# A change to a kernel

A Trainium2 kernel in raw Bass. Each change is traced through the code before it is run; then its result is given, and at the end why.

## The inputs

From the reference program:

~~~python
kernel_name = 'mk_conv_seq_d1_conv_nhwc256_r4_55cb96'
_drawn_inputs = setup_inputs
def setup_inputs(seed: int=0):
    np.random.seed(seed)
    _w = jnp.asarray
    def _rec_inputs():
        import jax
        import jax.numpy as jnp
        _gk = jax.random.key(seed)
        x = 7.22e-05 + 1 * jax.random.normal(jax.random.fold_in(_gk, 1), (8, 16, 16, 64), jnp.float32)
        return x
    x = _rec_inputs()
    def _L0_conv_setup():
        import jax, jax.numpy as jnp
        import numpy as np
        def _l2n(v, eps=1e-12):
            return v / (jnp.linalg.norm(v) + eps)
        def _sn(W, u):
            v = _l2n(W.T @ u)
            u_new = _l2n(W @ v)
            v = jax.lax.stop_gradient(v)
            u_new = jax.lax.stop_gradient(u_new)
            sigma = u_new @ (W @ v)
            return W / sigma
        def _conv1x1(x, W, b, u):
            return jnp.einsum('bhwc,cd->bhwd', x, _sn(W, u)) + b
        key = jax.random.key(seed)
        ks = jax.random.split(key, 14)
        B, H, W, C = (8, 16, 16, 64)
        Cq = C // 8
        s = lambda fan_in: 1.0 / np.sqrt(fan_in)
        return {'x': jax.random.normal(ks[0], (B, H, W, C), jnp.float32), 'Wf': jax.random.normal(ks[1], (C, Cq), jnp.float32) * s(C), 'bf': jnp.zeros((Cq,), jnp.float32), 'uf': jax.random.normal(ks[2], (C,), jnp.float32), 'Wg': jax.random.normal(ks[3], (C, Cq), jnp.float32) * s(C), 'bg': jnp.zeros((Cq,), jnp.float32), 'ug': jax.random.normal(ks[4], (C,), jnp.float32), 'Wh': jax.random.normal(ks[5], (C, C), jnp.float32) * s(C), 'bh': jnp.zeros((C,), jnp.float32), 'uh': jax.random.normal(ks[6], (C,), jnp.float32), 'Wc': jax.random.normal(ks[7], (C, C), jnp.float32) * s(C), 'bc': jnp.zeros((C,), jnp.float32), 'uc': jax.random.normal(ks[8], (C,), jnp.float32), 'gamma': jnp.float32(0.7)}
    _L0_conv_all = _L0_conv_setup()
    _L0_conv_in = {k: v for k, v in _L0_conv_all.items() if k in ('Wf', 'bf', 'uf', 'Wg', 'bg', 'ug', 'Wh', 'bh', 'uh', 'Wc', 'bc', 'uc', 'gamma')}
    del _L0_conv_all
    return {'x': x, 'L0_conv_Wf': _L0_conv_in['Wf'], 'L0_conv_bf': _L0_conv_in['bf'], 'L0_conv_uf': _L0_conv_in['uf'], 'L0_conv_Wg': _L0_conv_in['Wg'], 'L0_conv_bg': _L0_conv_in['bg'], 'L0_conv_ug': _L0_conv_in['ug'], 'L0_conv_Wh': _L0_conv_in['Wh'], 'L0_conv_bh': _L0_conv_in['bh'], 'L0_conv_uh': _L0_conv_in['uh'], 'L0_conv_Wc': _L0_conv_in['Wc'], 'L0_conv_bc': _L0_conv_in['bc'], 'L0_conv_uc': _L0_conv_in['uc'], 'L0_conv_gamma': _L0_conv_in['gamma']}
def setup_inputs(seed=0):
    import zlib
    import numpy as np
    out = dict(_drawn_inputs(seed))
    spreads = {'L0_conv_bf': (0.0, 0.8),
     'L0_conv_bg': (0.0, 0.369),
     'L0_conv_bh': (0.0, 0.1),
     'L0_conv_bc': (0.0, 0.1)}
    factors = {'L0_conv_uh': 3.383, 'L0_conv_uc': 3.322}
    for name, (base, spread) in spreads.items():
        noise = np.random.default_rng([zlib.crc32(name.encode()), seed]).standard_normal(out[name].shape)
        drawn = base * np.exp(spread * noise) if base else spread * noise
        out[name] = jnp.asarray(drawn.astype(out[name].dtype))
    for name, factor in factors.items():
        out[name] = (out[name] * factor).astype(out[name].dtype)
    return out
~~~

## The kernel

This version passes the check below.

~~~python
from contextlib import ExitStack
import numpy as np
import concourse.bass as bass
from concourse import mybir
P = 128
B, N, C, D = 8, 256, 64, 8
CHUNKS = 2
SETS = B // CHUNKS
PAIRS = SETS // 2
J = N // P
ROWS = P // SETS
BLOCKS = ROWS // D
V1 = C + 1
EPS = 1e-12
F32 = mybir.dt.float32
F32R = mybir.dt.float32r
ALU = mybir.AluOpType
ACT = mybir.ActivationFunctionType
AX_X = mybir.AxisListType.X
COLS = {}
_at = 0
for _name, _n in (("w_fg", D), ("w_hc", C), ("u_fg", 1), ("u_hc", 1), ("norm_rhs", 8), ("half", 2),
                  ("bias_g", 1), ("bias_f", 1), ("neg_level_g", 1), ("neg_level_f", 1), ("gamma", 1), ("b_h", 1),
                  ("w_g", 2 * ROWS), ("w_f", 2 * ROWS), ("w_hT", P), ("b_c", C)):
    COLS[_name] = (_at, _at + _n)
    _at += _n
NCONST = _at
def attention(nc, xt, x, consts, out):
    x_tok = x.rearrange("(s c) (p j) f -> c p s (j f)", c=CHUNKS, j=J)
    out_tok = out.rearrange("(s c) (p j) f -> c p s (j f)", c=CHUNKS, j=J)
    with ExitStack() as ctx:
        def sb(name, shape, dt=F32):
            return ctx.enter_context(nc.sbuf_tensor(name, shape, dt))
        def bank(name):
            return ctx.enter_context(nc.psum_tensor(name, [P, 512], F32))
        def sem(name):
            return ctx.enter_context(nc.semaphore(name))
        cst = sb("cst", [P, NCONST])
        x_t = sb("x_t", [P, CHUNKS, PAIRS, N])
        x_sb = sb("x_sb", [P, CHUNKS, SETS, J, C])
        y = sb("y", [P, 2])
        junk = sb("junk", [P, D + C])
        norm_rhs = sb("norm_rhs", [P, 2, 4])
        norms = sb("norms", [P, 2, 4])
        root = sb("root", [P, 8])
        recip_root = sb("recip_root", [P, 8])
        newton = sb("newton", [P, 8])
        newton2 = sb("newton2", [P, 8])
        r_y = sb("r_y", [P, 2, 2])
        r_w = sb("r_w", [P, 2, 2])
        r_w1 = sb("r_w1", [P, 2, 2])
        inv_sigma = sb("inv_sigma", [P, 2, 2])
        v_scale = sb("v_scale", [P, 1])
        bias_row = sb("bias_row", [P, C])
        bias_out = sb("bias_out", [P, C])
        w_v = sb("w_v", [P, 2, C])
        gf = sb("gf", [P, CHUNKS, 2, N])
        gf_hi = sb("gf_hi", [P, CHUNKS, 2, N], F32R)
        g_op = sb("g_op", [P, CHUNKS, N], F32R)
        f_lv = sb("f_lv", [P, CHUNKS, N], F32R)
        f_op = sb("f_op", [P, SETS, CHUNKS, N], F32R)
        ident = sb("ident", [P, P])
        neg_ones = sb("neg_ones", [P, P], F32R)
        v_sb = sb("v_sb", [P, CHUNKS, PAIRS, J, 2, V1])
        row_max = sb("row_max", [P, B, J])
        max_diag = sb("max_diag", [P, 2, J, P], F32R)
        p_t = sb("p_t", [P, 2, J, N])
        r_sum = sb("r_sum", [P, B, J])
        o_sb = sb("o_sb", [P, B, J, C])
        warm = sb("warm", [P, 512], mybir.dt.bfloat16)
        dummy = sb("act_warm", [P, 1])
        ps_norm = bank("ps_norm")
        ps_gf = [bank("ps_gf0"), bank("ps_gf1")]
        ps_s = [bank("ps_s0"), bank("ps_s1")]
        ps_st = [bank("ps_st0"), bank("ps_st1")]
        ps_v = bank("ps_v")
        def const(name, lo=0, hi=P):
            a, b = COLS[name]
            return cst[lo:hi, a:b]
        consts_in = sem("consts_in")
        xt_in = [sem("xt_in0"), sem("xt_in1")]
        x_in = [sem("x_in0"), sem("x_in1")]
        warm_set = sem("warm_set")
        zeros_set = sem("zeros_set")
        ident_zero = sem("ident_zero")
        ident_set = sem("ident_set")
        ones_set = sem("ones_set")
        t_ready = sem("t_ready")
        y_ready = sem("y_ready")
        norm_rhs_ready = sem("norm_rhs_ready")
        norms_ready = sem("norms_ready")
        roots_ready = sem("roots_ready")
        sigma_step = sem("sigma_step")
        sigma_ready = sem("sigma_ready")
        v_scale_ready = sem("v_scale_ready")
        bias_step = sem("bias_step")
        bias_ready = sem("bias_ready")
        x_bias_ready = sem("x_bias_ready")
        wv_ready = sem("wv_ready")
        wv_copied = sem("wv_copied")
        gf_ready = sem("gf_ready")
        gf_copied = sem("gf_copied")
        hi_ready = sem("hi_ready")
        g_ready = sem("g_ready")
        f_level_ready = sem("f_level_ready")
        f_ready = sem("f_ready")
        v_ready = sem("v_ready")
        v_copied = sem("v_copied")
        scores_ready = sem("scores_ready")
        max_ready = sem("max_ready")
        diag_ready = sem("diag_ready")
        scores_t_ready = sem("scores_t_ready")
        probs_ready = sem("probs_ready")
        out_ready = sem("out_ready")
        recip_ready = sem("recip_ready")
        scaled = sem("scaled")
        summed = sem("summed")
        stored = sem("stored")
        block = ctx.enter_context(nc.Block())
        def values(ps):
            return ps[:, :].rearrange("p (a j e f) -> p a j e f", a=PAIRS, j=J, e=2)
        squares = ps_norm[:, 256:264]
        def outputs(k):
            return ps_gf[k % 2][:, 0:2 * J * V1].rearrange("p (b j f) -> p b j f", b=2, j=J)
        @block.sync
        def _(sp):
            sp.dma_start(cst[:, :], consts).then_inc(consts_in, 16)
            sp.dma_start(x_t[:, 1], xt[:, 1]).then_inc(xt_in[1], 16)
            for c in range(CHUNKS):
                sp.dma_start(x_sb[:, c].rearrange("p s j f -> p s (j f)"), x_tok[c]).then_inc(x_in[c], 16)
            for k in range(B // 2):
                c, s = divmod(2 * k, SETS)
                sp.wait_ge(summed, k + 1)
                sp.dma_start(out_tok[c][:, s:s + 2],
                             o_sb[:, 2 * k:2 * k + 2].rearrange("p b j f -> p b (j f)")).then_inc(stored, 16)
            sp.wait_ge(stored, 16 * (B // 2))
        @block.gpsimd
        def _(pool):
            pool.memset(ident[:, :], 0.0).then_inc(ident_zero, 1)
            pool.wait_ge(ident_zero, 1)
            pool.affine_select(out=ident[:, :], in_=ident[:, :], compare_op=ALU.not_equal, fill=1.0, base=0,
                               pattern=[[-1, P]], channel_multiplier=1).then_inc(ident_set, 1)
            pool.memset(v_sb[:, :, :, :, :, C:V1], 1.0).then_inc(ones_set, 1)
            pool.wait_ge(bias_ready, 1)
            for c in range(CHUNKS):
                pool.wait_ge(x_in[c], 16)
                xs = x_sb[:, c].rearrange("p s j f -> p (s j) f")
                pool.tensor_tensor(xs, xs, bias_out[:, :].unsqueeze(1).to_broadcast([P, SETS * J, C]),
                                   ALU.add).then_inc(x_bias_ready, 1)
            for k in range(B // 2):
                c, s = divmod(2 * k, SETS)
                pool.wait_ge(scaled, k + 1)
                pool.wait_ge(x_bias_ready, c + 1)
                pool.tensor_tensor(o_sb[:, 2 * k:2 * k + 2], o_sb[:, 2 * k:2 * k + 2], x_sb[:, c, s:s + 2],
                                   ALU.add).then_inc(summed, 1)
        @block.scalar
        def _(act):
            act.dma_start(x_t[:, 0], xt[:, 0]).then_inc(xt_in[0], 16)
            act.wait_ge(warm_set, 1)
            act.activation(dummy[:, :], warm[:, 0:1], ACT.Exp)
            act.wait_ge(wv_ready, 1)
            act.wait_ge(zeros_set, 1)
            for e in range(2):
                act.activation(w_v[C * e:C * e + C, e, :], ps_v[C * e:C * e + C, 0:C], ACT.Copy).then_inc(wv_copied, 1)
            act.wait_ge(norms_ready, 1)
            act.activation(root[:, :], squares, ACT.Sqrt).then_inc(roots_ready, 1)
            act.wait_ge(sigma_ready, 1)
            act.wait_ge(consts_in, 16)
            def project(c):
                act.wait_ge(gf_ready, c + 1)
                for n, (name, w) in enumerate((("bias_g", 1), ("bias_f", 0))):
                    act.activation(gf[:, c, n], ps_gf[c][:, N * n:N * n + N], ACT.Identity, bias=const(name),
                                   scale=inv_sigma[:, 0, w:w + 1]).then_inc(gf_copied, 1)
            def copy_values(c):
                act.wait_ge(v_ready, c + 1)
                act.wait_ge(v_scale_ready, 1)
                act.activation(v_sb[:, c, :, :, :, 0:C], values([ps_v, ps_norm][c]), ACT.Copy,
                               scale=v_scale[:, 0:1]).then_inc(v_copied, 1)
            project(0)
            project(1)
            for i in range(B):
                act.wait_ge(scores_t_ready, i + 1)
                if i >= 2:
                    act.wait_ge(out_ready, i - 1)
                act.activation(p_t[:, i % 2].rearrange("p j n -> p (j n)"), ps_st[i % 2][:, :],
                               ACT.Exp).then_inc(probs_ready, 1)
                if i in (0, 1):
                    copy_values(i)
        @block.vector
        def _(dve):
            dve.memset(warm[:, :], 0.0).then_inc(warm_set, 1)
            dve.memset(w_v[:, :, :], 0.0).then_inc(zeros_set, 1)
            dve.memset(neg_ones[:, :].bitcast(F32), -1.0).then_inc(zeros_set, 1)
            dve.memset(f_op[:, :, :, :].bitcast(F32), 0.0).then_inc(zeros_set, 1)
            dve.wait_ge(t_ready, 1)
            dve.wait_ge(consts_in, 16)
            for n, (name, lo, w) in enumerate((("w_fg", 0, D), ("w_hc", D, C))):
                dve.tensor_tensor_reduce(junk[:, lo:lo + w], ps_norm[:, lo:lo + w], const(name), 1.0, 0.0, ALU.mult,
                                         ALU.add, y[:, n:n + 1]).then_inc(y_ready, 1)
            dve.wait_ge(y_ready, 2)
            dve.tensor_tensor(norm_rhs[:, :, 0:2], const("half").unsqueeze(1).to_broadcast([P, 2, 2]),
                              y[:, :].unsqueeze(2).to_broadcast([P, 2, 2]), ALU.mult).then_inc(norm_rhs_ready, 1)
            dve.tensor_copy(norm_rhs[:, :, 2:4],
                            const("norm_rhs").rearrange("p (n a) -> p n a", n=2)[:, :, 2:4]).then_inc(norm_rhs_ready, 1)
            dve.wait_ge(roots_ready, 1)
            dve.reciprocal(recip_root[:, :], root[:, :]).then_inc(sigma_step, 1)
            dve.wait_ge(sigma_step, 1)
            dve.tensor_tensor(newton[:, :], squares, recip_root[:, :], ALU.mult).then_inc(sigma_step, 1)
            dve.wait_ge(sigma_step, 2)
            dve.tensor_tensor(newton2[:, :], newton[:, :], root[:, :], ALU.add).then_inc(sigma_step, 1)
            dve.wait_ge(sigma_step, 3)
            dve.tensor_scalar(norms[:, :, :], newton2[:, :].rearrange("p (n a) -> p n a", n=2), 0.5, None,
                              ALU.mult).then_inc(sigma_step, 1)
            dve.wait_ge(sigma_step, 4)
            dve.reciprocal(r_y[:, :, :], norms[:, :, 0:2]).then_inc(sigma_step, 1)
            dve.wait_ge(sigma_step, 5)
            dve.scalar_tensor_tensor(out=r_w[:, :, :], in0=norms[:, :, 2:4], scalar=EPS, in1=r_y[:, :, :],
                                     op0=ALU.add, op1=ALU.mult).then_inc(sigma_step, 1)
            dve.wait_ge(sigma_step, 6)
            dve.tensor_scalar(r_w1[:, :, :], r_w[:, :, :], EPS, 1.0, ALU.mult, ALU.add).then_inc(sigma_step, 1)
            dve.wait_ge(sigma_step, 7)
            dve.tensor_tensor(inv_sigma[:, :, :], r_w1[:, :, :], r_w[:, :, :], ALU.mult).then_inc(sigma_ready, 1)
            dve.wait_ge(sigma_ready, 1)
            dve.tensor_scalar(v_scale[:, :], inv_sigma[:, 1, 0:1], inv_sigma[:, 1, 1:2], const("gamma"), ALU.mult,
                              ALU.mult).then_inc(v_scale_ready, 1)
            dve.scalar_tensor_tensor(out=bias_row[:, :], in0=ps_norm[:, 128:128 + C], scalar=inv_sigma[:, 1, 1:2],
                                     in1=const("b_c"), op0=ALU.mult, op1=ALU.add).then_inc(bias_step, 1)
            dve.wait_ge(bias_step, 1)
            dve.tensor_scalar(bias_out[:, :], bias_row[:, :], const("gamma"), None, ALU.mult).then_inc(bias_ready, 1)
            def split(c):
                dve.wait_ge(gf_copied, 2 * c + 2)
                dve.tensor_copy(gf_hi[:, c], gf[:, c]).then_inc(hi_ready, 1)
                dve.wait_ge(hi_ready, c + 1)
                dve.scalar_tensor_tensor(out=f_lv[:, c], in0=gf_hi[:, c, 1].bitcast(F32), scalar=const("neg_level_f"),
                                         in1=gf[:, c, 1], op0=ALU.mult, op1=ALU.add).then_inc(f_level_ready, 1)
                dve.scalar_tensor_tensor(out=g_op[:, c], in0=gf_hi[:, c, 0].bitcast(F32), scalar=const("neg_level_g"),
                                         in1=gf[:, c, 0], op0=ALU.mult, op1=ALU.add).then_inc(g_ready, 1)
                dve.wait_ge(f_level_ready, c + 1)
                for s in range(SETS):
                    rows = slice(ROWS * s, ROWS * s + ROWS)
                    dve.tensor_copy(f_op[rows, s, c], f_lv[rows, c]).then_inc(f_ready, 1)
            def maxima(i):
                dve.wait_ge(scores_ready, i + 1)
                dve.tensor_reduce(row_max[:, i], ps_s[i % 2][:, :].rearrange("p (j n) -> p j n", j=J), AX_X,
                                  ALU.max).then_inc(max_ready, 1)
                dve.wait_ge(max_ready, i + 1)
                if i >= 2:
                    dve.wait_ge(scores_t_ready, i - 1)
                for j in range(J):
                    dve.tensor_scalar(max_diag[:, i % 2, j], ident[:, :], row_max[:, i, j:j + 1], None,
                                      ALU.mult).then_inc(diag_ready, 1)
            def finish(k):
                dve.wait_ge(out_ready, 2 * k + 2)
                dve.reciprocal(r_sum[:, 2 * k:2 * k + 2], outputs(k)[:, :, :, C]).then_inc(recip_ready, 1)
                dve.wait_ge(recip_ready, k + 1)
                dve.tensor_tensor(o_sb[:, 2 * k:2 * k + 2], outputs(k)[:, :, :, 0:C],
                                  r_sum[:, 2 * k:2 * k + 2].unsqueeze(3).to_broadcast([P, 2, J, C]),
                                  ALU.mult).then_inc(scaled, 1)
            split(0)
            dve.wait_ge(ident_set, 1)
            for i in range(B):
                maxima(i)
                if i == 1:
                    split(1)
                if i % 2 == 0 and i >= 4:
                    finish(i // 2 - 2)
            finish(B // 2 - 2)
            finish(B // 2 - 1)
        @block.tensor
        def _(pe):
            mm = nc.tensor.matmul
            pe.wait_ge(warm_set, 1)
            for _ in range(WARM):
                mm(ps_s[0][:, :], warm[:, 0:P], warm[:, :], start=True, stop=True)
            pe.wait_ge(consts_in, 16)
            for lo in (0, C):
                rows = (lo, lo + C)
                for u, w, col, n in (("u_fg", "w_fg", 0, D), ("u_hc", "w_hc", D, C)):
                    mm(ps_norm[lo:lo + C, col:col + n], const(u, *rows).to_broadcast([C, C]), const(w, *rows),
                       start=True, stop=True)
            mm(ps_norm[:, 128:128 + C], const("b_h", C, P).to_broadcast([C, P]), const("w_hc", C, P),
               start=True, stop=True).then_inc(t_ready, 1)
            mm(ps_v[:, 0:C], const("w_hT", C, P), const("w_hc", C, P), start=True, stop=True).then_inc(wv_ready, 1)
            def project(c):
                pe.wait_ge(xt_in[c], 16)
                for n, w in enumerate(("w_g", "w_f")):
                    for a in range(PAIRS):
                        last = mm(ps_gf[c][2 * ROWS * a:2 * ROWS * (a + 1), N * n:N * n + N], const(w), x_t[:, c, a],
                                  start=True, stop=True)
                last.then_inc(gf_ready, 1)
            def values_of(c):
                if c == 0:
                    pe.wait_ge(wv_copied, 2)
                else:
                    pe.wait_ge(bias_step, 1)
                ps = values([ps_v, ps_norm][c])
                for a in range(PAIRS):
                    for j in range(J):
                        last = mm(ps[:, a, j].rearrange("p e f -> p (e f)"), x_t[:, c, a, P * j:P * j + P],
                                  w_v[:, :, :].rearrange("p e f -> p (e f)"), start=True, stop=True)
                last.then_inc(v_ready, 1)
            def scores(i):
                c, s = divmod(i, SETS)
                pe.wait_ge(g_ready, c + 1)
                pe.wait_ge(f_ready, i + 1)
                if i >= 2:
                    pe.wait_ge(max_ready, i - 1)
                for j in range(J):
                    last = mm(ps_s[i % 2][:, N * j:N * j + N], g_op[:, c, P * j:P * j + P], f_op[:, s, c],
                              start=True, stop=True)
                last.then_inc(scores_ready, 1)
            def scores_t(i):
                c, s = divmod(i, SETS)
                if i >= 2:
                    pe.wait_ge(probs_ready, i - 1)
                ps = ps_st[i % 2][:, :].rearrange("p (k n) -> p k n", k=J)
                for k in range(J):
                    mm(ps[:, k], f_op[:, s, c, P * k:P * k + P], g_op[:, c], start=(k == 0), stop=False,
                       skip_group_check=True)
                for j in range(J):
                    pe.wait_ge(diag_ready, J * i + j + 1)
                    for k in range(J):
                        last = mm(ps[:, k, P * j:P * j + P], neg_ones[:, :], max_diag[:, i % 2, j], start=False,
                                  stop=(j == J - 1 and k == J - 1), skip_group_check=True)
                last.then_inc(scores_t_ready, 1)
            def attend(i):
                c, s = divmod(i, SETS)
                a, e = divmod(s, 2)
                pe.wait_ge(probs_ready, i + 1)
                pe.wait_ge(v_copied, c + 1)
                if i % 2 == 0:
                    if i >= 4:
                        pe.wait_ge(scaled, i // 2 - 1)
                    else:
                        pe.wait_ge(gf_copied, i + 2)
                if i == 0:
                    pe.wait_ge(ones_set, 1)
                for j in range(J):
                    for k in range(J):
                        last = mm(outputs(i // 2)[:, i % 2, j], p_t[:, i % 2, k, P * j:P * j + P],
                                  v_sb[:, c, a, k, e], start=(k == 0), stop=(k == J - 1))
                last.then_inc(out_ready, 1)
            project(0)
            pe.wait_ge(norm_rhs_ready, 2)
            for n in range(2):
                last = mm(squares[:, 4 * n:4 * n + 4], y[:, n:n + 1].to_broadcast([P, P]), norm_rhs[:, n],
                          start=True, stop=True)
            last.then_inc(norms_ready, 1)
            project(1)
            values_of(0)
            pe.wait_ge(zeros_set, 3)
            scores(0)
            scores(1)
            values_of(1)
            for i in range(B):
                scores_t(i)
                if i + 2 < B:
                    scores(i + 2)
                if i >= 1:
                    attend(i - 1)
            attend(B - 1)
WARM = 8
def pack_constants(Wf, bf, uf, Wg, bg, ug, Wh, bh, uh, Wc, bc, uc, gamma):
    z = np.zeros((P, NCONST), np.float32)
    def col(name):
        return z[:, COLS[name][0]:COLS[name][1]]
    col("w_fg")[:C], col("w_fg")[C:] = Wf, Wg
    col("w_hc")[:C], col("w_hc")[C:] = Wh, Wc
    col("u_fg")[:, 0] = np.concatenate([uf, ug])
    col("u_hc")[:, 0] = np.concatenate([uh, uc])
    for n, u in enumerate((uf, ug, uh, uc)):
        col("norm_rhs")[C * (n % 2):C * (n % 2) + C, 4 * (n // 2) + 2 + n % 2] = u
    col("half")[:C, 0] = 1.0
    col("half")[C:, 1] = 1.0
    col("bias_g")[:, 0] = np.tile(bg, P // D)
    col("bias_f")[:, 0] = np.tile(bf, P // D)
    part = np.arange(P) // D % BLOCKS
    col("neg_level_g")[:, 0] = np.where(part // 2 == 1, -1.0, 0.0)
    col("neg_level_f")[:, 0] = np.where(part % 2 == 1, -1.0, 0.0)
    col("gamma")[:] = gamma
    col("b_h")[C:, 0] = bh
    for e in range(2):
        rows, cols = slice(C * e, C * e + C), slice(ROWS * e, ROWS * e + ROWS)
        col("w_g")[rows, cols] = np.tile(Wg, (1, BLOCKS))
        col("w_f")[rows, cols] = np.tile(Wf, (1, BLOCKS))
        col("w_hT")[C:, C * e:C * e + C] = Wh.T
    col("b_c")[:] = bc
    return z
def kernel(**inputs):
    import numpy as _np
    import concourse.bacc as _bacc
    from concourse.bass_utils import run_bass_kernel_spmd as _run
    a = {k.replace("L0_conv_", ""): _np.asarray(v) for k, v in inputs.items()}
    x = a.pop("x")
    shape = x.shape
    xt = x.reshape(PAIRS, 2, CHUNKS, P, J, C).transpose(1, 5, 2, 0, 4, 3).reshape(P, CHUNKS, PAIRS, N)
    arrays = {"in_xt": _np.ascontiguousarray(xt), "in_x": _np.ascontiguousarray(x.reshape(B, N, C)),
              "in_consts": pack_constants(**a)}
    nc = _bacc.Bacc("TRN2", target_bir_lowering=False, num_devices=1)
    args = [nc.dram_tensor(k, v.shape, F32, kind="ExternalInput").ap() for k, v in arrays.items()]
    out = nc.dram_tensor("out", (B, N, C), F32, kind="ExternalOutput").ap()
    attention(nc, *args, out)
    r = _run(nc, [arrays], core_ids=[0])
    return r.results[0]["out"].reshape(shape)
~~~

## The check

Each version is built for the chip and then run in the instruction-level simulator with its race detector on. The run must end, and the outputs must be finite and agree with the reference within bounds. A version can fail by a data race, a semaphore race, a deadlock, NaN or inf, wrong values, a read of memory that it has not written, or a refusal by the build. The simulator fills memory that was never written with NaN and refuses most reads of bytes that still belong to an earlier tile. The race detector takes semaphore waits and drains, with what follows from them, as order. Queue order serves between TensorE's matmuls and transposes, except in the row-tile case below; on another engine it does not order a compute instruction's write after an earlier compute instruction's read, whatever the distance. It also counts as data races, when nothing orders them, two engines on one PSUM bank and 32-partition quadrant, reads included; two matmuls from different row tiles of one tiling mode into one bank and quadrant; and two Pool instructions in which different Q7 cores both read or both write the same 16 partitions, the cores being counted from each operand's start partition. A wait on an engine's compute instruction covers its earlier compute instructions. Most reads of SBUF or PSUM bytes last written under another tensor's name are refused, padding included.

## Change 1, to the kernel above

~~~diff
--- before.py
+++ after.py
@@ -19,12 +19,13 @@
 AX_X = mybir.AxisListType.X
 COLS = {}
 _at = 0
-for _name, _n in (("w_fg", D), ("w_hc", C), ("u_fg", 1), ("u_hc", 1), ("norm_rhs", 8), ("half", 2),
-                  ("bias_g", 1), ("bias_f", 1), ("neg_level_g", 1), ("neg_level_f", 1), ("gamma", 1), ("b_h", 1),
-                  ("w_g", 2 * ROWS), ("w_f", 2 * ROWS), ("w_hT", P), ("b_c", C)):
+for _name, _n in (("w_fg", D), ("w_hc", C), ("u_fg", 1), ("u_hc", 1), ("norm_rhs", 8), ("half", 2), ("b_h", 1),
+                  ("w_g", 2 * ROWS), ("w_f", 2 * ROWS), ("bias_g", 1), ("bias_f", 1), ("neg_level_g", 1),
+                  ("neg_level_f", 1), ("gamma", 1), ("w_hT", P), ("b_c", C)):
     COLS[_name] = (_at, _at + _n)
     _at += _n
 NCONST = _at
+NORM_CONST = COLS["w_g"][0]
 def attention(nc, xt, x, consts, out):
     x_tok = x.rearrange("(s c) (p j) f -> c p s (j f)", c=CHUNKS, j=J)
     out_tok = out.rearrange("(s c) (p j) f -> c p s (j f)", c=CHUNKS, j=J)
@@ -40,12 +41,10 @@
         x_sb = sb("x_sb", [P, CHUNKS, SETS, J, C])
         y = sb("y", [P, 2])
         junk = sb("junk", [P, D + C])
-        norm_rhs = sb("norm_rhs", [P, 2, 4])
-        norms = sb("norms", [P, 2, 4])
+        twice_norm = sb("twice_norm", [P, 2, 4])
         root = sb("root", [P, 8])
         recip_root = sb("recip_root", [P, 8])
         newton = sb("newton", [P, 8])
-        newton2 = sb("newton2", [P, 8])
         r_y = sb("r_y", [P, 2, 2])
         r_w = sb("r_w", [P, 2, 2])
         r_w1 = sb("r_w1", [P, 2, 2])
@@ -67,8 +66,8 @@
         p_t = sb("p_t", [P, 2, J, N])
         r_sum = sb("r_sum", [P, B, J])
         o_sb = sb("o_sb", [P, B, J, C])
-        warm = sb("warm", [P, 512], mybir.dt.bfloat16)
-        dummy = sb("act_warm", [P, 1])
+        warm = sb("warm", [P, 2], mybir.dt.bfloat16)
+        table_out = sb("table_out", [P, 1])
         ps_norm = bank("ps_norm")
         ps_gf = [bank("ps_gf0"), bank("ps_gf1")]
         ps_s = [bank("ps_s0"), bank("ps_s1")]
@@ -77,6 +76,7 @@
         def const(name, lo=0, hi=P):
             a, b = COLS[name]
             return cst[lo:hi, a:b]
+        norm_consts_in = sem("norm_consts_in")
         consts_in = sem("consts_in")
         xt_in = [sem("xt_in0"), sem("xt_in1")]
         x_in = [sem("x_in0"), sem("x_in1")]
@@ -115,25 +115,32 @@
         recip_ready = sem("recip_ready")
         scaled = sem("scaled")
         summed = sem("summed")
+        last_done = sem("last_done")
         stored = sem("stored")
         block = ctx.enter_context(nc.Block())
         def values(ps):
             return ps[:, :].rearrange("p (a j e f) -> p a j e f", a=PAIRS, j=J, e=2)
+        norm_rhs = const("norm_rhs").rearrange("p (n a) -> p n a", n=2)
         squares = ps_norm[:, 256:264]
         def outputs(k):
             return ps_gf[k % 2][:, 0:2 * J * V1].rearrange("p (b j f) -> p b j f", b=2, j=J)
         @block.sync
         def _(sp):
-            sp.dma_start(cst[:, :], consts).then_inc(consts_in, 16)
+            sp.dma_start(cst[:, 0:NORM_CONST], consts[:, 0:NORM_CONST]).then_inc(norm_consts_in, 16)
+            sp.dma_start(cst[:, NORM_CONST:], consts[:, NORM_CONST:]).then_inc(consts_in, 16)
             sp.dma_start(x_t[:, 1], xt[:, 1]).then_inc(xt_in[1], 16)
             for c in range(CHUNKS):
                 sp.dma_start(x_sb[:, c].rearrange("p s j f -> p s (j f)"), x_tok[c]).then_inc(x_in[c], 16)
-            for k in range(B // 2):
+            for k in range(B // 2 - 1):
                 c, s = divmod(2 * k, SETS)
                 sp.wait_ge(summed, k + 1)
                 sp.dma_start(out_tok[c][:, s:s + 2],
                              o_sb[:, 2 * k:2 * k + 2].rearrange("p b j f -> p b (j f)")).then_inc(stored, 16)
-            sp.wait_ge(stored, 16 * (B // 2))
+            for i in (B - 2, B - 1):
+                sp.wait_ge(last_done, J * (i - (B - 2)) + J)
+                sp.dma_start(out_tok[i // SETS][:, i % SETS],
+                             o_sb[:, i].rearrange("p j f -> p (j f)")).then_inc(stored, 16)
+            sp.wait_ge(stored, 16 * (B // 2 + 1))
         @block.gpsimd
         def _(pool):
             pool.memset(ident[:, :], 0.0).then_inc(ident_zero, 1)
@@ -147,7 +154,7 @@
                 xs = x_sb[:, c].rearrange("p s j f -> p (s j) f")
                 pool.tensor_tensor(xs, xs, bias_out[:, :].unsqueeze(1).to_broadcast([P, SETS * J, C]),
                                    ALU.add).then_inc(x_bias_ready, 1)
-            for k in range(B // 2):
+            for k in range(B // 2 - 1):
                 c, s = divmod(2 * k, SETS)
                 pool.wait_ge(scaled, k + 1)
                 pool.wait_ge(x_bias_ready, c + 1)
@@ -157,7 +164,7 @@
         def _(act):
             act.dma_start(x_t[:, 0], xt[:, 0]).then_inc(xt_in[0], 16)
             act.wait_ge(warm_set, 1)
-            act.activation(dummy[:, :], warm[:, 0:1], ACT.Exp)
+            act.activation(table_out[:, :], warm[:, 0:1], ACT.Sqrt)
             act.wait_ge(wv_ready, 1)
             act.wait_ge(zeros_set, 1)
             for e in range(2):
@@ -193,32 +200,28 @@
             dve.memset(neg_ones[:, :].bitcast(F32), -1.0).then_inc(zeros_set, 1)
             dve.memset(f_op[:, :, :, :].bitcast(F32), 0.0).then_inc(zeros_set, 1)
             dve.wait_ge(t_ready, 1)
-            dve.wait_ge(consts_in, 16)
+            dve.wait_ge(norm_consts_in, 16)
             for n, (name, lo, w) in enumerate((("w_fg", 0, D), ("w_hc", D, C))):
                 dve.tensor_tensor_reduce(junk[:, lo:lo + w], ps_norm[:, lo:lo + w], const(name), 1.0, 0.0, ALU.mult,
                                          ALU.add, y[:, n:n + 1]).then_inc(y_ready, 1)
             dve.wait_ge(y_ready, 2)
             dve.tensor_tensor(norm_rhs[:, :, 0:2], const("half").unsqueeze(1).to_broadcast([P, 2, 2]),
                               y[:, :].unsqueeze(2).to_broadcast([P, 2, 2]), ALU.mult).then_inc(norm_rhs_ready, 1)
-            dve.tensor_copy(norm_rhs[:, :, 2:4],
-                            const("norm_rhs").rearrange("p (n a) -> p n a", n=2)[:, :, 2:4]).then_inc(norm_rhs_ready, 1)
             dve.wait_ge(roots_ready, 1)
             dve.reciprocal(recip_root[:, :], root[:, :]).then_inc(sigma_step, 1)
             dve.wait_ge(sigma_step, 1)
             dve.tensor_tensor(newton[:, :], squares, recip_root[:, :], ALU.mult).then_inc(sigma_step, 1)
             dve.wait_ge(sigma_step, 2)
-            dve.tensor_tensor(newton2[:, :], newton[:, :], root[:, :], ALU.add).then_inc(sigma_step, 1)
+            dve.tensor_tensor(twice_norm[:, :, :].rearrange("p n a -> p (n a)"), newton[:, :], root[:, :],
+                              ALU.add).then_inc(sigma_step, 1)
             dve.wait_ge(sigma_step, 3)
-            dve.tensor_scalar(norms[:, :, :], newton2[:, :].rearrange("p (n a) -> p n a", n=2), 0.5, None,
-                              ALU.mult).then_inc(sigma_step, 1)
+            dve.reciprocal(r_y[:, :, :], twice_norm[:, :, 0:2]).then_inc(sigma_step, 1)
             dve.wait_ge(sigma_step, 4)
-            dve.reciprocal(r_y[:, :, :], norms[:, :, 0:2]).then_inc(sigma_step, 1)
+            dve.scalar_tensor_tensor(out=r_w[:, :, :], in0=twice_norm[:, :, 2:4], scalar=2 * EPS, in1=r_y[:, :, :],
+                                     op0=ALU.add, op1=ALU.mult).then_inc(sigma_step, 1)
             dve.wait_ge(sigma_step, 5)
-            dve.scalar_tensor_tensor(out=r_w[:, :, :], in0=norms[:, :, 2:4], scalar=EPS, in1=r_y[:, :, :],
-                                     op0=ALU.add, op1=ALU.mult).then_inc(sigma_step, 1)
+            dve.tensor_scalar(r_w1[:, :, :], r_w[:, :, :], EPS, 1.0, ALU.mult, ALU.add).then_inc(sigma_step, 1)
             dve.wait_ge(sigma_step, 6)
-            dve.tensor_scalar(r_w1[:, :, :], r_w[:, :, :], EPS, 1.0, ALU.mult, ALU.add).then_inc(sigma_step, 1)
-            dve.wait_ge(sigma_step, 7)
             dve.tensor_tensor(inv_sigma[:, :, :], r_w1[:, :, :], r_w[:, :, :], ALU.mult).then_inc(sigma_ready, 1)
             dve.wait_ge(sigma_ready, 1)
             dve.tensor_scalar(v_scale[:, :], inv_sigma[:, 1, 0:1], inv_sigma[:, 1, 1:2], const("gamma"), ALU.mult,
@@ -243,12 +246,12 @@
                 dve.wait_ge(scores_ready, i + 1)
                 dve.tensor_reduce(row_max[:, i], ps_s[i % 2][:, :].rearrange("p (j n) -> p j n", j=J), AX_X,
                                   ALU.max).then_inc(max_ready, 1)
+            def diagonal(i):
                 dve.wait_ge(max_ready, i + 1)
                 if i >= 2:
                     dve.wait_ge(scores_t_ready, i - 1)
-                for j in range(J):
-                    dve.tensor_scalar(max_diag[:, i % 2, j], ident[:, :], row_max[:, i, j:j + 1], None,
-                                      ALU.mult).then_inc(diag_ready, 1)
+                dve.tensor_tensor(max_diag[:, i % 2], ident[:, :].unsqueeze(1).to_broadcast([P, J, P]),
+                                  row_max[:, i].unsqueeze(2).to_broadcast([P, J, P]), ALU.mult).then_inc(diag_ready, 1)
             def finish(k):
                 dve.wait_ge(out_ready, 2 * k + 2)
                 dve.reciprocal(r_sum[:, 2 * k:2 * k + 2], outputs(k)[:, :, :, C]).then_inc(recip_ready, 1)
@@ -258,21 +261,32 @@
                                   ALU.mult).then_inc(scaled, 1)
             split(0)
             dve.wait_ge(ident_set, 1)
+            maxima(0)
             for i in range(B):
-                maxima(i)
-                if i == 1:
+                if i + 1 < B:
+                    maxima(i + 1)
+                diagonal(i)
+                if i == 0:
                     split(1)
-                if i % 2 == 0 and i >= 4:
-                    finish(i // 2 - 2)
-            finish(B // 2 - 2)
-            finish(B // 2 - 1)
+                if i % 2 == 1 and i >= 3:
+                    finish(i // 2 - 1)
+            dve.wait_ge(x_bias_ready, CHUNKS)
+            for i in (B - 2, B - 1):
+                dve.wait_ge(out_ready, i + 1)
+                dve.reciprocal(r_sum[:, i], outputs(i // 2)[:, i % 2, :, C]).then_inc(recip_ready, 1)
+                dve.wait_ge(recip_ready, B // 2 - 1 + i - (B - 2) + 1)
+                for j in range(J):
+                    dve.scalar_tensor_tensor(out=o_sb[:, i, j], in0=outputs(i // 2)[:, i % 2, j, 0:C],
+                                             scalar=r_sum[:, i, j:j + 1], in1=x_sb[:, i // SETS, i % SETS, j],
+                                             op0=ALU.mult, op1=ALU.add).then_inc(last_done, 1)
         @block.tensor
         def _(pe):
             mm = nc.tensor.matmul
             pe.wait_ge(warm_set, 1)
             for _ in range(WARM):
-                mm(ps_s[0][:, :], warm[:, 0:P], warm[:, :], start=True, stop=True)
-            pe.wait_ge(consts_in, 16)
+                mm(ps_s[0][:, 0:256], warm[:, 0:1].to_broadcast([P, P]), warm[:, 0:1].to_broadcast([P, 256]),
+                   start=True, stop=True)
+            pe.wait_ge(norm_consts_in, 16)
             for lo in (0, C):
                 rows = (lo, lo + C)
                 for u, w, col, n in (("u_fg", "w_fg", 0, D), ("u_hc", "w_hc", D, C)):
@@ -280,7 +294,6 @@
                        start=True, stop=True)
             mm(ps_norm[:, 128:128 + C], const("b_h", C, P).to_broadcast([C, P]), const("w_hc", C, P),
                start=True, stop=True).then_inc(t_ready, 1)
-            mm(ps_v[:, 0:C], const("w_hT", C, P), const("w_hc", C, P), start=True, stop=True).then_inc(wv_ready, 1)
             def project(c):
                 pe.wait_ge(xt_in[c], 16)
                 for n, w in enumerate(("w_g", "w_f")):
@@ -317,11 +330,11 @@
                 for k in range(J):
                     mm(ps[:, k], f_op[:, s, c, P * k:P * k + P], g_op[:, c], start=(k == 0), stop=False,
                        skip_group_check=True)
+                pe.wait_ge(diag_ready, i + 1)
                 for j in range(J):
-                    pe.wait_ge(diag_ready, J * i + j + 1)
-                    for k in range(J):
-                        last = mm(ps[:, k, P * j:P * j + P], neg_ones[:, :], max_diag[:, i % 2, j], start=False,
-                                  stop=(j == J - 1 and k == J - 1), skip_group_check=True)
+                    last = mm(ps[:, :, P * j:P * j + P], neg_ones[:, :],
+                              max_diag[:, i % 2, j].unsqueeze(1).to_broadcast([P, J, P]), start=False,
+                              stop=(j == J - 1), skip_group_check=True)
                 last.then_inc(scores_t_ready, 1)
             def attend(i):
                 c, s = divmod(i, SETS)
@@ -340,8 +353,10 @@
                         last = mm(outputs(i // 2)[:, i % 2, j], p_t[:, i % 2, k, P * j:P * j + P],
                                   v_sb[:, c, a, k, e], start=(k == 0), stop=(k == J - 1))
                 last.then_inc(out_ready, 1)
+            pe.wait_ge(consts_in, 16)
+            mm(ps_v[:, 0:C], const("w_hT", C, P), const("w_hc", C, P), start=True, stop=True).then_inc(wv_ready, 1)
             project(0)
-            pe.wait_ge(norm_rhs_ready, 2)
+            pe.wait_ge(norm_rhs_ready, 1)
             for n in range(2):
                 last = mm(squares[:, 4 * n:4 * n + 4], y[:, n:n + 1].to_broadcast([P, P]), norm_rhs[:, n],
                           start=True, stop=True)
@@ -359,7 +374,7 @@
                 if i >= 1:
                     attend(i - 1)
             attend(B - 1)
-WARM = 8
+WARM = 15
 def pack_constants(Wf, bf, uf, Wg, bg, ug, Wh, bh, uh, Wc, bc, uc, gamma):
     z = np.zeros((P, NCONST), np.float32)
     def col(name):
~~~

### Trace

1. Hunks in diff order.
 - `COLS`: reordered, and `NORM_CONST` is the start of `w_g`.
 - Buffers: `norm_rhs`, `norms` and `newton2` go; `twice_norm` comes. `warm` shrinks to [P, 2], and `table_out` replaces `dummy`.
 - Semaphores `norm_consts_in` and `last_done` are new. `norm_rhs` becomes a view of `cst`.
 - Sync: the constants load is split in two; stores of images 6 and 7 are separate.
 - Pool: the final addition runs for 3 pairs.
 - Scalar: the first activation is Sqrt.
 - Vector: new norm waits, one `norm_rhs_ready` increment, a shorter `sigma_step` chain.
 - Vector: `maxima` and `diagonal` are split, `diag_ready` counts one per image, and a new tail handles images 6 and 7.
 - Tensor: broadcast warm operands, a moved `w_hT` product, merged diagonal products. `WARM` is 15.

2. Constants layout. 8 + 64 + 1 + 1 + 8 + 2 + 1 = 85, so `NORM_CONST` is 85 and the first load brings `w_fg`, `w_hc`, `u_fg`, `u_hc`, `norm_rhs`, `half` and `b_h`. The products before `t_ready` read only those, after `pe.wait_ge(norm_consts_in, 16)`. `pack_constants` addresses columns by name, so it follows the order. The two loads write disjoint columns.

3. Does Vector read `gamma` and `b_c` with no wait on `consts_in`? It reads them after `dve.wait_ge(roots_ready, 1)`. Scalar raises that after `norms_ready`, and Tensor raises `norms_ready` after its `pe.wait_ge(consts_in, 16)`. The chain orders the second load before both reads. The `neg_level_*` reads come later still, and Scalar waits on `consts_in` itself for the biases.

4. `norm_rhs` in place. Vector writes columns 0:2 of each half after `norm_consts_in`; columns 2:4 come from the load. Tensor reads after `norm_rhs_ready` >= 1, the single increment left. It also writes `squares` into bank `ps_norm` after that; the Vector reads of that bank ended before `y_ready` 2, which precedes the increment. `ps_v` and `ps_gf0` are other banks, so the moved product and `project(0)` do not collide with those reads.

5. Norm arithmetic. `twice_norm` = s/root + root = 2·norm. `r_y` = 1/(2·ny), and `r_w` = (2·nw + 2·EPS)/(2·ny), which equals the old value. `sigma_step` goes recip 1, newton 2, twice 3, r_y 4, r_w 5, r_w1 6, with waits 1, 2, 3, 4, 5, 6 each in front of its reader. `inv_sigma` is unchanged.

6. Warm-up. `warm` has both elements set before `warm_set`. Tensor reads column 0 with step 0: stationary [P, 128], moving [P, 256], output 256 fp32 in `ps_s0`. Zeros give finite zeros. `scores(0)` later rewrites that whole bank with start=True on the same engine, and Vector reads it only after `scores_ready`. Sqrt of 0 is 0, and nobody reads `table_out`.

7. Diagonals. `tensor_tensor` writes [P, 2, 128] of `max_diag`, ident times the row maximum per j, the same values as the two old instructions, with all operands in SBUF. In `scores_t(i)`, `pe.wait_ge(diag_ready, i + 1)` matches one increment per image. The merged product writes `ps[:, :, P*j:P*j+P]`, 2 runs of 128 columns at step 256, inside one 2 KiB bank, with a moving [P, 2, 128] whose repeat is step 0. It is 256 columns, below 512. Both k runs receive -max for the queries of block j, as before. The first product's start cleared the bits and the first two products set all 512, so these accumulate.

8. Can the look-ahead deadlock or overwrite? At i = 0 Vector runs `maxima(1)`, which needs `scores(1)`, issued before Tensor's loop. Then come `diagonal(0)` and `split(1)`, which needs `gf_copied` 4 from Scalar's `project(1)`, before Scalar's loop. At i = 3 `maxima(4)` needs `scores(4)`, issued in Tensor trip 2 after `scores_t(2)`, which needs `diagonal(2)`, done; it also needs `f_ready` 5 and `g_ready` 2 from `split(1)`. At i = 7 only `diagonal(7)` runs, needing `scores_t_ready` 6. `scores(i+2)` waits `max_ready` >= i+1, so `maxima(i)` has read bank i%2 before it is rewritten. `diagonal(i)` waits `scores_t_ready` >= i-1 before reusing its slot. No cycle appears.

9. `finish` runs at i = 3, 5, 7 for k = 0, 1, 2. `finish(0)` needs `out_ready` 2, from `attend(1)` in Tensor trip 2; `attend(4)` needs `scaled` 1 in trip 5. `attend(6)` needs `scaled` 2 from `finish(1)` at i = 5, which needs `attend(3)` from trip 4. `finish(2)` needs `out_ready` 6 from trip 6. These all close. For each of them both images of a pair are complete before Vector touches the bank.

10. The tail's counts. `recip_ready` is 3 after the finishes; the waits are 3+0+1 = 4 and 3+1+1 = 5, correct. `last_done` reaches 2 after image 6 and 4 after image 7; sync waits for 2 and 4. Stores total 3 + 2 = 5, and the wait is 16·5. `x_bias_ready` >= 2 orders Pool's biased `x_sb` before Vector's read. Only one tensor input is in PSUM. Output slices [P, 128] match on both sides.

11. The tail's PSUM accesses. For i = 6, is Tensor finished with the bank Vector reads? `outputs(3)` is `ps_gf[1]`. Images 6 and 7 both live in that bank: 130 columns for image 6, then 130 for image 7. Vector waits only `dve.wait_ge(out_ready, i + 1)`, that is 7, which covers `attend(6)`. It then reads `outputs(3)[:, 0, :, C]` for the reciprocal and `outputs(3)[:, 0, j, 0:C]` in the two fused instructions.

12. `attend(7)` writes `outputs(3)[:, 1, j]` in the same bank, on all 128 partitions. Its waits are `probs_ready` 8 and `v_copied` 2; the `scaled` wait is under `if i % 2 == 0`, so it does not apply. Does `probs_ready` 8 depend on Vector's tail? Scalar's exp(7) waits `scores_t_ready` 8 and `out_ready` 6, and `scores_t(7)` needs `diag_ready` 8, all before the tail. Does the tail's image-6 part depend on `attend(7)`? It needs only `out_ready` 7, `x_bias_ready` and its own increments. Neither side is ordered.

13. Columns are disjoint, but the Trainium skill's PSUM page states that a TensorE write and a VectorE access collide on the same bank and quadrant even at disjoint columns, and that guarding must go by bank, not by address. The check counts this as a data race. All four quadrants are shared. The old `finish(3)` waited for `out_ready` 8, which excluded this overlap.

14. Weighing. Constants, norms, diagonals, counters and the schedule close. The merged product with a two-run output is the only new operand shape with some build risk, and nothing printed makes it illegal. The unordered pair, Vector's reads of image 6 in `ps_gf1` against `attend(7)`, is present on every schedule. The forecast is a PSUM bank race there.

Verdict before the run: it fails with a data race (chance of passing: 5 in 100).

### Result

The version failed with a data race.

~~~text
PsumBankConflict: PSUM bank conflict (core 0): DVE READ(ps_gf1) and the earlier PE WRITE(ps_gf1) both use PSUM bank 2, partitions 0-31, and nothing orders them: the earlier instruction is PE instruction #119 and engine DVE is only synchronized with PE instructions through #115.
Prior Instruction I-436 :  PE Matmult out=[dt.float32@ps_gf1_set+195:[[512, 128], [1, 65]]] in=[dt.float32@v_sb_set+975:[[1040, 128], [1, 65]], dt.float32@p_t_set+896:[[1024, 128], [1, 128]]] start_tensor_calc=False stop_tensor_calc=True tile_size=(128, 128) tile_position=(0, 0)  update:S[out_ready]++1
Current Instruction I-241 : DVE Reciprocal wait:S[out_ready]>=7 out=[dt.float32@r_sum_set+12:[[16, 128], [1, 2]]] in=[dt.float32@ps_gf1_set+64:[[512, 128], [65, 2]]]  update:S[recip_ready]++1
~~~

## Trying a fix

Steps 11 to 14 found it. Prior offset 195 is image 7, j = 1, from `attend(7)`, PE #119; the current Reciprocal at offset 64, waiting for 7, is image 6's. The wait covers PE through #115 only. Image 7 needs another bank.

~~~diff
--- before.py
+++ after.py
@@ -125,4 +125,8 @@
         def outputs(k):
             return ps_gf[k % 2][:, 0:2 * J * V1].rearrange("p (b j f) -> p b j f", b=2, j=J)
+        def image_output(i):
+            if i == B - 1:
+                return ps_s[0][:, 0:J * V1].rearrange("p (j f) -> p j f", j=J)
+            return outputs(i // 2)[:, i % 2]
         @block.sync
         def _(sp):
@@ -274,8 +278,8 @@
             for i in (B - 2, B - 1):
                 dve.wait_ge(out_ready, i + 1)
-                dve.reciprocal(r_sum[:, i], outputs(i // 2)[:, i % 2, :, C]).then_inc(recip_ready, 1)
+                dve.reciprocal(r_sum[:, i], image_output(i)[:, :, C]).then_inc(recip_ready, 1)
                 dve.wait_ge(recip_ready, B // 2 - 1 + i - (B - 2) + 1)
                 for j in range(J):
-                    dve.scalar_tensor_tensor(out=o_sb[:, i, j], in0=outputs(i // 2)[:, i % 2, j, 0:C],
+                    dve.scalar_tensor_tensor(out=o_sb[:, i, j], in0=image_output(i)[:, j, 0:C],
                                              scalar=r_sum[:, i, j:j + 1], in1=x_sb[:, i // SETS, i % SETS, j],
                                              op0=ALU.mult, op1=ALU.add).then_inc(last_done, 1)
@@ -351,5 +355,5 @@
                 for j in range(J):
                     for k in range(J):
-                        last = mm(outputs(i // 2)[:, i % 2, j], p_t[:, i % 2, k, P * j:P * j + P],
+                        last = mm(image_output(i)[:, j], p_t[:, i % 2, k, P * j:P * j + P],
                                   v_sb[:, c, a, k, e], start=(k == 0), stop=(k == J - 1))
                 last.then_inc(out_ready, 1)
~~~

`attend(7)` now writes `ps_s0`, while Vector's image-6 tail reads `ps_gf1`. The last read of `ps_s0` is `maxima(6)`, before `diagonal(7)`; Tensor waits for `diag_ready` 8 before `attend(7)`, so reuse is ordered. `J * V1` is 130 columns, within the bank, and no count or allocation changes. The remaining risk is a fault later in the tail that the stopped run hid; its counters and shapes recount correctly. Chance of passing: 93 in 100.

The patched version passed the check.

The pass confirms that `ps_s0` serves image 7 without a new wait: Tensor waits for `diag_ready` 8 first, which follows `maxima(6)`. This cures the fault and gives up no overlap and no part of the change, since image 6's tail may still run beside `attend(7)`. `ps_s1` would also do, as `maxima(7)` precedes `diagonal(7)`. It was not run on a chip.

## Why change 1 failed

The rule is in the Trainium skill's PSUM page: TensorE and VectorE must be kept apart by bank and quadrant, even at disjoint columns. Before the change, `finish(3)` waited for both images of the pair before any read, and that protected the same `attend` lines. By that page's measurements an overlap raises `PSUM_COLLISION` and a colliding read mostly returns wrong data, so a chip is at risk whenever the accesses overlap.

The trace in hindsight. The forecast was right, and by the real cause. Steps 11 to 13 decided it, and they hold. Step 8's words "At i = 7 only `diagonal(7)` runs" are wrong as they stand: no `maxima` runs there, but `finish(2)` does, as step 9 says. The slip changes no conclusion, since `diagonal(7)` comes first. The patched version keeps the split constants load, the in-place `norm_rhs`, the broadcast warm-up and the merged two-run diagonal product, so its pass settles the build doubt of step 14 and bears out the ordering found in steps 3, 4 and 8, for the check and not for a chip.

To carry over. When a consumer of paired PSUM results is split so that it starts after the first half, check whether the second half's matmuls write the same bank and quadrants, and whether any wait separates them; disjoint columns do not.
